# A change to a kernel

A Trainium2 kernel in raw Bass. Each change is traced through the code before it is run; then its result is given, and at the end why.

## The inputs

From the reference program:

~~~python
kernel_name = 'mk_xattn_ffn_d4_seqx_r8_a8e6a6'
~~~

The reference program's inputs, by name, type and shape:

~~~text
x: float32 [4, 512, 128]
ctx_1024: float32 [4, 77, 128]
mask_1xSxS2_ff0: float32 [1, 512, 77]
mask_BxSxS2_bk0: bool [4, 512, 77]
L0_xattn_fm_w: float32 [8, 8]
L0_xattn_fm_b: float32 [8]
L0_xattn_fc_w: float32 [128, 256]
L0_xattn_fc_b: float32 [128]
L0_ffn_Wg: float32 [128, 8]
L0_ffn_Ws1: float32 [128, 256]
L0_ffn_Ws3: float32 [128, 256]
L0_ffn_Ws2: float32 [256, 128]
L0_ffn_We1: float32 [8, 128, 256]
L0_ffn_We3: float32 [8, 128, 256]
L0_ffn_We2: float32 [8, 256, 128]
L1_xattn_Wq: float32 [128, 128]
L1_xattn_bq: float32 [128]
L1_xattn_Wk: float32 [128, 128]
L1_xattn_bk: float32 [128]
L1_xattn_Wv: float32 [128, 128]
L1_xattn_bv: float32 [128]
L1_xattn_Wo: float32 [128, 128]
L1_xattn_bo: float32 [128]
L1_ffn_gate_w: float32 [8, 128]
L1_ffn_gate_b: float32 [8]
L1_ffn_w1: float32 [8, 128, 512]
L1_ffn_b1: float32 [8, 512]
L1_ffn_w2: float32 [8, 512, 128]
L1_ffn_b2: float32 [8, 128]
L2_xattn_kernel_q: float32 [1, 1, 128, 128]
L2_xattn_kernel_k: float32 [1, 1, 128, 128]
L2_xattn_kernel_v: float32 [1, 1, 128, 128]
L2_xattn_bias_q: float32 [128]
L2_xattn_bias_k: float32 [128]
L2_xattn_bias_v: float32 [128]
L2_ffn_W1: float32 [512, 128]
L2_ffn_b1: float32 [512]
L2_ffn_W2: float32 [128, 512]
L2_ffn_b2: float32 [128]
L2_ffn_scale: float32 []
L3_xattn_Wq: float32 [128, 128]
L3_xattn_Wkv: float32 [128, 256]
L3_xattn_Wproj: float32 [128, 128]
L3_xattn_bproj: float32 [128]
L3_ffn_ln1_g: float32 [128]
L3_ffn_ln1_b: float32 [128]
L3_ffn_ln2_g: float32 [128]
L3_ffn_ln2_b: float32 [128]
L3_ffn_wq: float32 [128, 128]
L3_ffn_bq: float32 [128]
L3_ffn_wk: float32 [128, 128]
L3_ffn_bk: float32 [128]
L3_ffn_wv: float32 [128, 128]
L3_ffn_bv: float32 [128]
L3_ffn_wo: float32 [128, 128]
L3_ffn_bo: float32 [128]
L3_ffn_gate_w: float32 [128, 8]
L3_ffn_gate_b: float32 [8]
L3_ffn_w1: float32 [8, 128, 512]
L3_ffn_b1: float32 [8, 512]
L3_ffn_w2: float32 [8, 512, 128]
L3_ffn_b2: float32 [8, 128]
~~~

## The kernel

This version passes the check below. Parts that the changes do not touch are left out, as marked.

~~~python
from contextlib import ExitStack
from itertools import islice
import numpy as np
import concourse.bass as bass
from concourse import mybir
F32 = mybir.dt.float32
F32R = mybir.dt.float32r
BF16 = mybir.dt.bfloat16
U8 = mybir.dt.uint8
I32 = mybir.dt.int32
ALU = mybir.AluOpType
ACT = mybir.ActivationFunctionType
# ... lines 13 to 32 left out
    def at(self, *key):
        return self.sem, self.place[key] if Signal.sure else 0
# ... lines 35 to 41 left out
    def wait_ge(self, sem, value):
        if value and self.met.get(sem.name, 0) < value:
            self.met[sem.name] = value
            self.e.wait_ge(sem, value)
# ... lines 46 to 53 left out
class Banks:
# ... lines 55 to 63 left out
    def free(self, k):
        self.order.append(k)
# ... lines 66 to 70 left out
    def take(self, signal, *key):
# ... lines 72 to 74 left out
        self.order.append(k)
# ... lines 76 to 83 left out
def weave(*streams):
    def time(k):
        s, n = streams[k], at[k]
# ... lines 87 to 89 left out
    at, live = [0] * len(streams), set(range(len(streams)))
    while live:
        k = min(live, key=lambda i: (time(i), i))
        try:
            next(streams[k][0])
# ... lines 95 to 97 left out
def by_turns(*streams):
    live = list(streams)
# ... lines 100 to 111 left out
def program(nc, A, out):
    with ExitStack() as ctx:
        def sb(name, cols, dt=F32):
            return ctx.enter_context(nc.sbuf_tensor(name, [128, cols], dt))
        signals = []
        def signal(name, by=1):
            signals.append(Signal(ctx.enter_context(nc.semaphore(name)), by))
            return signals[-1]
        def mm(e, o, l, r, first=True, last=True):
            return e.matmul(o, l, r, start=first, stop=last, skip_group_check=True)
        PS = ctx.enter_context(nc.psum_tensor("PS", [128, 8, 512], F32))
# ... lines 123 to 133 left out
        S1 = sb("S1", 1024)
# ... lines 135 to 142 left out
        OT = sb("OT", 2048)
# ... lines 144 to 203 left out
        w1v = S1[:, :]
        b2r = S1[:, :]
        w4 = S1[:, :]
        w3 = S0[:, 0:1024]
        S2v = S2[:, :]
        KP = RB[:, 0:CK]
        VP = RB[:, 512:1024]
        QP = RB[:, 1024:2048]
        LT = RB[:, 2048:6144]
        W1x = RB[:, 6144:7168]
        W2x = RB[:, 7168:8192]
        Yb = [RB[:, 512 * b:512 * b + 512] for b in range(NB)]
        V4 = [RB[:, 2048:4096], RB[:, 4096:6144]]
        G3 = [S2[:, 0:512], S2[:, 512:1024], S0[:, 0:512], S0[:, 512:1024]]
        C3 = S2[:, 1024:1408]
        M3 = S0[:, 1024:1280]
        BS = [CT[:, 0:60], CT[:, 60:120]]
        P3 = [CT[:, 120:192], CT[:, 192:264]]
        raws3 = [V4[0][:, 0:512], V4[0][:, 512:1024]]
        xts3 = [V4[0][:, 1024:1536], V4[0][:, 1536:2048]]
        H0 = [RB[:, 512 * b:512 * b + 512] for b in range(NB)]
        raws0 = [RB[:, 2048 + 512 * n:2560 + 512 * n] for n in range(2)]
        xts0 = [RB[:, 3072 + 512 * n:3584 + 512 * n] for n in range(2)]
        G0 = [[RB[:, 4096 + 1024 * b + 512 * n:4608 + 1024 * b + 512 * n] for n in range(2)] for b in range(NB)]
        hid0 = [OT[:, 256 * n:256 * n + 256] for n in range(3)]
        hidT0 = [OT[:, 768 + 256 * n:1024 + 256 * n] for n in range(3)]
        res0 = [CX[:, 1024 + 512 * n:1536 + 512 * n] for n in range(2)]
        w0 = [S1[:, 512 + 8 * b:520 + 8 * b] for b in range(NB)]
        P0 = [S1[:, 544 + 72 * g:616 + 72 * g] for g in range(2)]
        M0 = S1[:, 688:1024]
        C0 = S0[:, 0:128 + 8 * NT0]
        T1 = S0[:, 512:1024]
        raws1 = [OT[:, 0:512], OT[:, 512:1024]]
        outs1 = [OT[:, 1024:1536], OT[:, 1536:2048]]
        xts1 = [OC[:, 0:512], OC[:, 512:1024]]
        CP = [(0, 128), (128, 128), (256, 64)]
        quads = [(512 * q, min(4, NT - 4 * q)) for q in range((NT + 3) // 4)]
        quads0 = [(g, 512 * q, min(4, NT0 - 4 * q)) for g in range(2) for q in range(Q0)]
        tiles0 = [(Q0 * g + i // 4, i % 4) for g in range(2) for i in range(NT0)]
        def v8(ap):
            return ap.rearrange("p (a b) -> p a b", b=8)
        def v4(ap):
            return ap.rearrange("p (t e) -> p t e", t=4)
        def over8(ap):
            return ap.rearrange("p (t o) -> p t o", o=1).broadcast_to((128, 4, 8))
        class Att:
            def __init__(self, vd, scale, wq, wk, wv, wo, bq, bk, bv, n0, ready, expo=False, mask=False):
                self.vd, self.scale, self.nq = vd, scale, vd // 8
                self.wq, self.wk, self.wv, self.wo, self.bq, self.bk, self.bv = wq, wk, wv, wo, bq, bk, bv
                self.n0, self.ready, self.expo, self.mask = n0, ready, expo, mask
                self.rows = [msk[:, 36 + r % 2:37 + r % 2] if expo else msk[:, 32 + r:33 + r] for r in range(4)]
                self.km = KM[n0 % 2]
        four = lambda ap: ap.rearrange("p (g c) -> p g c", g=4)
        one = lambda ap: ap.rearrange("p (c n) -> p c n", c=1)
        two = lambda ap: ap.rearrange("p (c n) -> p c n", c=2)
        r8 = 1.0 / float(np.sqrt(np.float32(8)))
        a0 = Att(16, 1.0 / float(np.sqrt(np.float32(128))), two(wv0), two(wv0), wvp, two(S0[:, 1024:1280]),
                 cols[:, 0:1], cols[:, 0:1], bv0, 0, "l0", expo=True)
        a1 = Att(8, r8, one(w1v[:, 0:128]), one(w1v[:, 128:256]), w1v[:, 256:384], one(w1v[:, 384:512]),
                 cols[:, 2:3], cols[:, 6:7], bias[0:NK, 640:768], 1, "l1")
        a3 = Att(8, float(8 ** -0.5), one(w3[:, 0:128]), one(w3[:, 128:256]), w3[:, 256:384], one(w3[:, 384:512]),
                 None, None, None, 2, "l3x", mask=True)
        class Self:
            vd, scale, ready = 8, r8, "l3s"
            wq, wk, wv, wo = w4[:, 0:128], w4[:, 128:256], w4[:, 256:384], one(w4[:, 384:512])
            bq, bk = cols[:, 17:18], cols[:, 18:19]
        a4 = Self()
        units = [(kind, b) for kind in ("l0x", "l0f", "l1x", "l2x", "l2f", "l3x") for b in range(NB)]
        att = {"l0x": a0, "l1x": a1, "l3x": a3}
        rows = {"l0x": 0, "l1x": 1, "l2f": 2, "l3x": 3}
        def queries_at(i):
            return CX[:, 2048 * (i % 2):2048 * (i % 2) + 1024].rearrange("p (c n) -> p c n", c=2)
        def outputs_at(key, r):
            if key[0] == "s" or key[0] % 2 == 0:
                return OT[:, 512 * r:512 * r + 512]
            return CX[:, 1024 + 2048 * (r // 2) + 512 * (r % 2):1536 + 2048 * (r // 2) + 512 * (r % 2)]
        ld = {n: signal("ld_" + n, 16) for n in
              ("l0", "l0b", "ctx", "c", "x0", "x1", "x2", "x3", "c2", "rb", "cb", "l0f", "l1", "l2", "zero", "zero3",
               "l1f", "l2w", "l3x", "l3f", "l1b", "l3s", "l3sel", "l2m", "c3", "c0", "zero0")}
        mq = [signal("mq0", 16), signal("mq1", 16)]
        sc1 = [signal(f"sc1{b}", 16) for b in range(NB)]
        ex = [signal("exa", 16), signal("exb", 16)]
        eo = [signal("eoa", 16), signal("eob", 16)]
        gq = [signal(f"gq{b}", 16) for b in range(NB)]
        lq = [signal("lq0", 16), signal("lq1", 16)]
        q3in = [signal(f"s3{b}", 16) for b in range(NB)]
        q3x = [signal("f30", 16), signal("f31", 16)]
        q3o = [[signal(f"o3{g}{i}", 16) for i in range(4)] for g in range(2)]
        q3g = [signal(f"g3{b}", 16) for b in range(NB)]
        q0in = [signal(f"s0{b}", 16) for b in range(NB)]
        q0x = [signal("f00", 16), signal("f01", 16)]
        q0o = [[signal(f"o0{g}{i}", 16) for i in range(2)] for g in range(2)]
        q0g = [signal(f"g0{b}", 16) for b in range(NB)]
        fin = signal("fin", 16)
        turned, projected, raw, mxT = signal("turned"), signal("projected"), signal("raw"), signal("mxT")
        scored, weighed, finT, finN, outp = signal("scored"), signal("weighed"), signal("finT"), signal("finN"), signal("outp")
        kproj, vproj, logit, up0, down0 = signal("kproj"), signal("vproj"), signal("logit"), signal("up0"), signal("down0")
        capT, capU, capD, pe2 = signal("capT"), signal("capU"), signal("capD"), signal("pe2")
        e3, e0 = signal("e3"), signal("e0")
        hT, qact, kact, kcA, expd, xone = signal("hT"), signal("qact"), signal("kact"), signal("kcA"), signal("expd"), signal("xone")
        vact, oc, aroute, silu, capA, act2, a3e = (signal("vact"), signal("oc"), signal("aroute"), signal("silu"), signal("capA"),
                                                   signal("act2"), signal("a3e"))
        mts, ots, a0e = signal("mts"), signal("ots"), signal("a0e")
        init, lnd, normed, qsplit, ksplit, kcD = signal("init"), signal("lnd"), signal("normed"), signal("qsplit"), signal("ksplit"), signal("kcD")
        rmax, mtc, vprep, otc, den_, onorm, resid = (signal("rmax"), signal("mtc"), signal("vprep"), signal("otc"), signal("den"),
                                                     signal("onorm"), signal("resid"))
        route_, glu, mixed, capV, dve2, d3e, masks, gath = (signal("route"), signal("glu"), signal("mixed"), signal("capV"), signal("dve2"),
                                                             signal("d3e"), signal("masks"), signal("gath"))
        d0e, comb = signal("d0e"), signal("comb")
        pinit, rstd, xrow = signal("pinit"), signal("rstd"), signal("xrow")
        banks = Banks(range(8))
        aslots = Banks(range(8))
        eslots = Banks(range(len(exps)))
        def x_at(i):
            kind, b = units[i]
            if kind == "l0x":
                return ld[f"x{b}"].all()
            if kind == "l1x":
                return comb.at(b)
            if kind == "l2x":
                return gath.at(b)
            return resid.at(i - 4)
        def h_free(i):
            j = i - 2
            if j < 0:
                return None, 0
            kind, b = units[j]
            if kind == "l0f":
                return up0.at(j, 1, 1)
            if kind == "l2x":
                return pe2.at(j, "q")
            if kind == "l2f":
                return pe2.at(j, "up", 3)
            return projected.at(j, att[kind].nq - 1)
        def own_free(i):
            if units[i][0] == "l0f":
                return None, 0
            return turned.at(i - 6 if i in (8, 9) else i - 2) if i >= 2 else (None, 0)
        def q_free(key, g):
            j = before.get(key[0])
            return scored.at(j, 3, 3) if j is not None else (None, 0)
        def qs_free(s):
            if s >= 3:
                return scored.at("s", s - 3, 3, 1)
            return finT.at(23, 3) if s >= 2 else scored.at(22, 3, 3)
        def ks_free(s):
            return scored.at("s", s - 3, 3, 1) if s >= 3 else scored.at(23, 3, 3)
        def half(j):
            return slice(64 * (j // 2), 64 * (j // 2) + 64)
        before = {2: 0, 3: 1, 8: 2, 9: 3, 10: 8, 11: 9, 20: 10, 21: 11, 22: 20, 23: 21}
        def mx_free(key):
            return mxT.at(before[key[0]]) if key[0] in before else init.at("mxc")
        def rt_free(key):
            if key[0] == "r":
                return route_.at("p0", 1, "slot", 2 + key[1]) if key[1] < 2 else route_.at("r", key[1] - 2, "w")
            if key[0] == "r3":
                return onorm.at(22 + key[1], 3) if key[1] < 2 else route_.at("p3", 0, "slot", key[1] - 2)
            i = key[0]
            if i < 8:
                return route_.at("p0", 0, "slot", i - 6) if i >= 6 else (None, 0)
            return route_.at("r", i - 18, "w") if i < 22 else onorm.at(i - 2, 3)
        def ot_free(key):
            if key[0] == "s":
                return finT.at(*(("s", key[1] - 1) if key[1] else (22,)), 3)
            i = key[0]
            if i in before:
                return e0.at("d", 2 * NT0 - 1) if i == 8 else q0o[1][1].all() if i == 9 else finT.at(before[i], 3)
            return ld["zero3"].all() if i == 0 else gath.at(3) if i == 20 else (None, 0)
        def oc_free(key):
            if key[0] == "s":
                return outp.at(*(("s", key[1] - 1) if key[1] else (23,)))
            i = key[0]
            return vprep.at("l0", 3) if i == 0 else capU.at(7, 3) if i == 20 else outp.at(3 if i == 8 else i - 1)
        def tensor(e, w):
            def turn(i):
                k, free = banks.take(hT, i)
                w.wait_ge(*free)
                w.wait_ge(*normed.at(i))
                w.wait_ge(*ld["c"].all())
                H = H0[units[i][1]] if units[i][0] == "l0f" else Hv[i % 2]
                for t in range(4):
                    m = e.transpose(PS[:, k, 128 * t:128 * t + 128], H[:, 128 * t:128 * t + 128], ident[:, :])
                m.then_inc(*turned(i))
                banks.hold(k)
                yield
                banks.free(k)
                yield
            def norm(i):
                return none()
            def prepare(a):
                w.wait_ge(*ld[a.ready].all())
                w.wait_ge(*ld["ctx"].all())
                if a.expo:
                    w.wait_ge(*init.at("blk"))
                for c in range(a.nq):
                    k, free = banks.take(kact, a.n0, c)
                    w.wait_ge(*free)
                    mm(e, PS[:, k, 0:CK], a.wk[:, c, :], CT[:, :]).then_inc(*kproj(a.n0, c))
                    banks.hold(k)
                    yield
                    banks.free(k)
                yield
                n = NH * a.vd
                if a.expo:
                    w.wait_ge(*init.at("wvp"))
                for b in range(NB):
                    k, free = banks.take(vprep, a.ready, b)
                    w.wait_ge(*free)
                    mm(e, PS[0:NK, k, 0:n], CT[:, NKP * b:NKP * b + NK], a.wv).then_inc(*vproj(a.ready, b))
                    banks.hold(k)
                    yield
                    banks.free(k)
            def front(i):
                kind, b = units[i]
                if kind == "l2x":
                    yield from turn(i)
                    yield from l2x_front(i)
                elif kind == "l2f":
                    yield from turn(i)
                    yield from l2f_front(i)
                else:
                    yield from cross_front(i)
            def ahead(i):
                kind, b = units[i]
                a = att[kind]
                w.wait_ge(*banks.take_at(1, hT, i))
                w.wait_ge(*normed.at(i))
                w.wait_ge(*ld["c"].all())
                for t in range(4):
                    m = e.transpose(PS[:, 1, 128 * t:128 * t + 128], Hv[i % 2][:, 128 * t:128 * t + 128], ident[:, :])
                m.then_inc(*turned(i))
                yield
                for c in range(a.nq):
                    w.wait_ge(*banks.take_at(1 - c, qact, i, c))
                    w.wait_ge(*hT.at(i))
                    w.wait_ge(*ld[a.ready].all())
# ... lines 440 to 475 left out
            def values(i, r):
# ... lines 477 to 487 left out
            def cross_back(i):
# ... lines 489 to 492 left out
                for r in range(4):
# ... lines 494 to 505 left out
                    if r:
                        values(i, r - 1)
                        yield
            def finish(a, key, fixed):
                nc2 = NH * a.vd // 128
                for j in range(4):
                    k, free = (2 + j % 2, banks.take_at(2 + j % 2, onorm, *key, j)) if fixed else banks.take(onorm, *key, j)
                    w.wait_ge(*free)
                    w.wait_ge(*(ots if key[0] == "s" else otc).at(*key, 3))
                    for hg in range(4):
                        m = e.transpose(PS[:, k, 128 * hg:128 * hg + 128], outputs_at(key, hg)[:, 128 * j:128 * j + 128], ident[:, :])
                    m.then_inc(*finT(*key, j))
# ... lines 518 to 535 left out
            def tail(i):
                kind, b = units[i]
                if kind in att:
                    values(i, 3)
# ... lines 540 to 806 left out
            def first(s):
                b, g = s // 4, s % 4
                w.wait_ge(*pinit.at("sel"))
                for n, (N, done) in enumerate(((QN[b % 2], qact), (KNv[b % 2], kact))):
                    k, free = banks.take(done, "s", s)
                    w.wait_ge(*free)
                    w.wait_ge(*qsplit.at("n", b, n))
                    mm(e, PS[:, k, :], SELm[:, 2 * n, g, :], N[0], True, False)
                    mm(e, PS[:, k, :], SELm[:, 2 * n + 1, g, :], N[1], False, True).then_inc(*(kproj if n else projected)("s", s))
                    yield from idle(3 if n else 2)
# ... lines 817 to 847 left out
            def fourth(s):
                b, g, par = s // 4, s % 4, s // 4 % 2
                vv = V4[par].rearrange("p (c h k) -> p c h k", c=4, h=16)
                w.wait_ge(*banks.take_at(7, ots, "s", b, g))
# ... lines 852 to 865 left out
            def tail4(b):
                return finish(a4, ("s", b), False)
# ... lines 868 to 990 left out
            order(norm, ahead, front, back, tail, prepare, route, capacity, l2_prepare, self_norms, first, second, maxima, third, fourth, tail4,
                  route3, place3, experts3, gather3, gate, shared, place0, experts0, gather0, hook)
        def scalar(e, w):
            def turn(i):
# ... lines 995 to 997 left out
                e.activation(HTv[i % 2], PS[:, banks.of(hT, i), :], ACT.Copy).then_inc(*hT(i))
# ... lines 999 to 1001 left out
            def prepare(a):
                for c in range(a.nq):
# ... lines 1004 to 1012 left out
                    elif a.bk is None:
                        e.activation(EK[c], P, ACT.Copy).then_inc(*kact(a.n0, c))
# ... lines 1015 to 1021 left out
                    for r in range(1, 4 // a.nq, 2):
                        r += c * 4 // a.nq
                        m = e.activation(a.km[:, :, r, :], EK[c][:, :, 0:NK], ACT.Copy, scale=a.rows[r])
# ... lines 1025 to 1047 left out
            def ahead(i):
# ... lines 1049 to 1052 left out
                e.activation(HTv[i % 2], PS[:, 1, :], ACT.Copy).then_inc(*hT(i))
                yield
                for c in range(a.nq):
# ... lines 1056 to 1061 left out
                    elif a.bq is None:
                        e.activation(Q[:, c, :], P, ACT.Copy).then_inc(*qact(i, c))
# ... lines 1064 to 1111 left out
            def finish(a, key):
                nc2 = NH * a.vd // 128
                yield from idle(4)
                for c in range(nc2):
                    w.wait_ge(*finN.at(*key, c))
                    w.wait_ge(*oc_free(key))
                    e.activation(OC[:, 512 * c:512 * c + 512], PS[:, banks.of(oc, *key, c), :], ACT.Copy).then_inc(*oc(*key, c))
# ... lines 1119 to 1145 left out
            def experts0():
                def turn0(q):
# ... lines 1148 to 1151 left out
                    e.activation(xts0[q % 2][:, 0:128 * n], PS[:, banks.of(a0e, "x", q), 0:128 * n], ACT.Copy).then_inc(*a0e("x", q))
                def up(i):
                    w.wait_ge(*e0.at("u", i))
                    w.wait_ge(*(e0.at("m", i - 3) if i >= 3 else finT.at(2, 3)))
                    e.activation(hid0[i % 3], PS[:, banks.of(d0e, "h", i), 0:256], ACT.Silu).then_inc(*a0e("s", i))
                    yield
                def middle(i):
                    if i % 2:
                        w.wait_ge(*e0.at("m", i))
                        w.wait_ge(*(e0.at("d", i - 3) if i >= 3 else finT.at(2, 3)))
                        e.activation(hidT0[i % 3], PS[:, banks.of(a0e, "m", i), 0:256], ACT.Copy).then_inc(*a0e("m", i))
                    yield
                def down(i):
# ... lines 1165 to 1167 left out
                    if t == n - 1 and q % 2 == 0:
                        w.wait_ge(*e0.at("d", i))
                        w.wait_ge(*o0_free(q))
                        e.activation(res0[q % 2][:, 0:128 * n], PS[:, 6, 0:128 * n], ACT.Copy).then_inc(*a0e("o", q))
# ... lines 1172 to 1174 left out
            def route(b):
# ... lines 1176 to 1178 left out
                e.activation(T1, PS[:, banks.of(aroute, b, "T"), :], ACT.Copy).then_inc(*aroute(b, "T"))
# ... lines 1180 to 1186 left out
                    for c in range(4):
                        if c % 2 == 0:
                            P = slot[(4 * x + c) % 8]
                            w.wait_ge(*(capD.at(x - 2) if x >= 2 else weighed.at(11, 3)))
                            w.wait_ge(*capU.at(x, c))
                            w.wait_ge(*ld["l2"].all())
                            e.activation(P[:, 0:CAP], PS[:, banks.of(capA, "m", x, c), 0:CAP], ACT.Relu,
                                         bias=b1t[:, 4 * x + c:4 * x + c + 1], scale=1.0).then_inc(*capA("m", x, c))
                        yield
                yield
                yield from up(0)
                for x in range(8):
                    if x < 7:
                        yield
                        yield from up(x + 1)
                    yield
            def l2_prepare():
                w.wait_ge(*pe2.at("k"))
                w.wait_ge(*capD.at(7))
                w.wait_ge(*ld["cb"].all())
                e.activation(KP, PS[:, banks.of(act2, "k"), 0:CK], ACT.Relu, bias=cols[:, 11:12], scale=1.0).then_inc(*act2("k"))
                yield
            def self_norms(b):
                yield from idle(9)
                w.wait_ge(*turned.at("s", b))
                w.wait_ge(*(projected.at("n", b - 2, 1) if b >= 2 else projected.at(22 + b, 0)))
                w.wait_ge(*ld["cb"].all())
                e.activation(HTv[b % 2], PS[:, banks.of(hT, "s", b), :], ACT.Identity, bias=cols[:, 26:27],
                             scale=cols[:, 25:26]).then_inc(*hT("s", b))
                yield from idle(2)
                for n, (N, bias_) in enumerate(((QN[b % 2], a4.bq), (KNv[b % 2], a4.bk))):
                    w.wait_ge(*projected.at("n", b, n))
                    if b == 1:
                        w.wait_ge(*finT.at(23, 3))
                        w.wait_ge(*scored.at(23, 3, 3))
                    elif b >= 2:
                        w.wait_ge(*(kproj if n else projected).at("s", 4 * b - 5))
                    e.activation(N[0], PS[:, banks.of(qsplit, "n", b, n), :], ACT.Identity, bias=bias_, scale=1.0).then_inc(*qact("n", b, n))
                    yield
            def first(s):
                yield
                w.wait_ge(*projected.at("s", s))
                w.wait_ge(*qs_free(s))
                e.activation(QS[s % 3], PS[:, banks.of(qact, "s", s), :], ACT.Copy).then_inc(*qact("s", s))
                yield from idle(2)
                w.wait_ge(*kproj.at("s", s))
                w.wait_ge(*ks_free(s))
                for n in range(2):
                    e.activation(KS[s % 3][n], PS[:, banks.of(kact, "s", s), :], ACT.Identity, bias=msk[:, 44 + n:45 + n],
                                 scale=msk[:, 42 + n:43 + n]).then_inc(*kact("s", s))
                    yield
            def second(s):
                yield from idle(8)
            def maxima(s):
                w.wait_ge(*mxT.at("s", s))
                w.wait_ge(*(mq[s % 2].at("s", s - 2) if s >= 2 else scored.at(23, 3, 3)))
                e.activation(MTs[s % 2][0:16, :], PS[0:16, banks.of(mts, "s", s), 0:128], ACT.Copy).then_inc(*mts("s", s))
                yield
            def third(s):
                for c in range(4):
                    for p2 in range(2):
                        p, free = eslots.take(weighed, "s", s, c, p2)
                        w.wait_ge(*free)
                        w.wait_ge(*scored.at("s", s, c, p2))
                        k = banks.of(expd, "s", s, c, p2)
                        e.activation(exps[p].rearrange("p (a n) -> p a n", a=2), PS[:, k:k + 2, :], ACT.Exp, bias=0.0,
                                     scale=a4.scale).then_inc(*expd("s", s, c, p2))
                        yield
            def fourth(s):
                b, g = s // 4, s % 4
                yield from idle(8)
                w.wait_ge(*weighed.at("s", s, 3))
                w.wait_ge(*ot_free(("s", b)))
                e.activation(OT[:, 512 * g:512 * g + 512], PS[:, 7, :], ACT.Copy).then_inc(*ots("s", b, g))
                yield
            def tail4(b):
                return finish(a4, ("s", b))
            def route3(b):
                yield from idle(5)
                w.wait_ge(*e3.at("T", b))
                if b:
                    w.wait_ge(*e3.at("logit", b - 1))
                e.activation(slot[9], PS[:, banks.of(a3e, b, "T"), :], ACT.Identity, bias=cols[:, 28:29], scale=cols[:, 27:28]).then_inc(*a3e(b, "T"))
                yield from idle(11)
                w.wait_ge(*e3.at("w", b))
                if b >= 2:
                    w.wait_ge(*outp.at(23))
                e.activation(G3[b][0:8, :], PS[0:8, banks.of(a3e, b, "w"), :], ACT.Copy).then_inc(*a3e(b, "w"))
                yield from idle(2)
            def place3(g):
                yield from idle(14)
            def experts3(g):
                def turn3(q):
                    yield
                    n = quads[q][1]
                    w.wait_ge(*e3.at("x", g, q))
                    w.wait_ge(*x3_free(g, q))
                    e.activation(xts3[q % 2][:, 0:128 * n], PS[:, banks.of(a3e, g, "x", q), 0:128 * n], ACT.Identity,
                                 bias=cols[:, 28:29], scale=cols[:, 27:28]).then_inc(*a3e(g, "x", q))
                def up(i):
                    if i % 2 == 0:
                        w.wait_ge(*e3.at("u", g, i))
                        w.wait_ge(*p3_free(g, "m", i))
                        e.activation(slot[i % 3], PS[:, banks.of(a3e, g, "u", i), :], ACT.Copy).then_inc(*a3e(g, "u", i))
                    yield
                def middle(i):
                    if i % 2:
                        w.wait_ge(*e3.at("m", g, i))
                        w.wait_ge(*p3_free(g, "d", i))
                        w.wait_ge(*route_.at("p3", g, "bias"))
                        k = banks.of(a3e, g, "m", i)
                        for c in range(4):
                            m = e.activation(slot[3 + i % 3][:, 128 * c:128 * c + 128], PS[:, k, 128 * c:128 * c + 128], ACT.Relu,
                                             bias=BS[g][:, 4 * i + c:4 * i + c + 1], scale=1.0)
                        m.then_inc(*a3e(g, "m", i))
                    yield
                def down(i):
                    yield
                    q, t = i // 4, i % 4
                    n = quads[q][1]
                    if t == n - 1 and q % 2 == 0:
                        w.wait_ge(*e3.at("d", g, i))
                        w.wait_ge(*o3_free(g, q))
                        e.activation(slot[6 + q % 2][:, 0:128 * n], PS[:, banks.of(a3e, g, "o", q), 0:128 * n], ACT.Copy).then_inc(*a3e(g, "o", q))
                yield from turn3(0)
                yield from expert_steps(up, turn3, middle, down)
            def gather3(b):
                return none()
            order(norm, ahead, front, back, tail, prepare, route, capacity, l2_prepare, self_norms, first, second, maxima, third, fourth, tail4,
                  route3, place3, experts3, gather3, gate, shared, place0, experts0, gather0, lambda *a: None)
        def vector(e, w):
            def layernorm(src, dst, par, key, ready, free):
                s6 = st[:, 24 * par:24 * par + 24]
                s2 = mv[:, 8 * par:8 * par + 8].rearrange("p (t c) -> p t c", t=4)
                var, inv = ve[:, 8 * par:8 * par + 4], ve[:, 8 * par + 4:8 * par + 8]
                w.wait_ge(*ready)
                for t in range(4):
                    m = e.bn_stats(s6[:, 6 * t:6 * t + 6], src[:, 128 * t:128 * t + 128])
                m.then_inc(*lnd(*key, "s"))
                yield
                w.wait_ge(*lnd.at(*key, "s"))
                for t in range(4):
                    m = e.bn_aggr(s2[:, t, :], s6[:, 6 * t:6 * t + 6])
                m.then_inc(*lnd(*key, "a"))
                w.wait_ge(*lnd.at(*key, "a"))
                e.tensor_scalar(var, s2[:, :, 1], EPS, None, ALU.add).then_inc(*lnd(*key, "v"))
# ... lines 1333 to 1340 left out
            def norm(i):
                kind, b = units[i]
                if kind == "l2x":
                    G = OT[:, 512 * b:512 * b + 512]
# ... lines 1345 to 1460 left out
            def values(i, r):
                w.wait_ge(*weighed.at(i, r))
                w.wait_ge(*ot_free((i,)))
# ... lines 1464 to 1468 left out
                e.tensor_copy(outputs_at((i,), r), PS[:, 0, :]).then_inc(*otc(i, r))
            def cross_back(i):
                for r in range(4):
                    yield
                    if r:
                        values(i, r - 1)
                        yield
            def finish(a, key, par, dst, row, x1=None):
                vd, nc2 = a.vd, NH * a.vd // 128
                for j in range(4):
                    O = PS[:, banks.of(onorm, *key, j), :].rearrange("p (h c) -> p h c", c=32)
                    R = den[:, 64 * par + 16 * j:64 * par + 16 * j + 16]
                    w.wait_ge(*finT.at(*key, j))
# ... lines 1482 to 1501 left out
            def tail(i):
# ... lines 1503 to 1505 left out
                values(i, 3)
# ... lines 1507 to 1629 left out
            def experts0():
# ... lines 1631 to 1637 left out
                def middle(i):
                    if i % 2 == 0:
                        w.wait_ge(*e0.at("m", i))
                        w.wait_ge(*(e0.at("d", i - 3) if i >= 3 else finT.at(2, 3)))
# ... lines 1642 to 1730 left out
            def capacity():
# ... lines 1732 to 1745 left out
                def down(x):
# ... lines 1747 to 1750 left out
                    w.wait_ge(*(eo[x % 2].at(x - 2) if x >= 2 else finT.at(11, 3)))
# ... lines 1752 to 1792 left out
            def first(s):
                yield from idle(5)
# ... lines 1795 to 1809 left out
            def tail4(b):
                return finish(a4, ("s", b), b % 2, Yb[b], xrow.at("y", b))
# ... lines 1812 to 1949 left out
            e.memset(OT[:, :], 0.0).then_inc(*init("ot"))
# ... lines 1951 to 1970 left out
            order(norm, ahead, front, back, tail, prepare, route, capacity, l2_prepare, self_norms, first, second, maxima, third, fourth, tail4,
                  route3, place3, experts3, gather3, gate, shared, place0, experts0, gather0, hook)
        def gpsimd(e, w):
# ... lines 1974 to 1985 left out
            def gather(b):
# ... lines 1987 to 1990 left out
                for t in range(4):
                    c = 512 * b + 128 * t
                    e.indirect_dma_start(OT[:, c:c + 128], None, dout,
# ... lines 1994 to 2021 left out
            def tail4(b):
                yield from idle(6)
                w.wait_ge(*resid.at("s", b))
                e.tensor_tensor(Xb[b], Xb[b], Yb[b], ALU.add).then_inc(*xrow("f", b))
# ... lines 2026 to 2083 left out
            order(norm, nothing, nothing, nothing, nothing, nothing, route, nothing, nothing, self_norms, nothing, nothing, nothing, nothing, nothing, tail4,
                  route3, place3, nothing, gather3, nothing, nothing, place0, nothing, gather0, hook)
        def sync(e, w):
# ... lines 2087 to 2106 left out
            def capacity():
                def fetch(x):
                    for q in sc1:
                        w.wait_ge(*q.all())
                    w.wait_ge(*(capT.at(x - 2) if x >= 2 else finT.at(11, 3)))
# ... lines 2112 to 2237 left out
            load("l1", S1[:, 0:512], A["l1_w"])
# ... lines 2239 to 2244 left out
            for i in range(2):
                z = d0[i].rearrange("(p t) d -> p (t d)", p=128)
                load("zero0", z[:, 0:2048], OT[:, 0:2048])
                load("zero0", z[:, 2048:128 * NT0], OT[:, 0:128 * NT0 - 2048])
            for i in range(2):
                load("zero", dbuf[1280 * i:1280 * i + 1280, :].rearrange("(p t) d -> p (t d)", p=128), OT[:, 0:1280])
            for i in range(2):
                load("zero3", d3[i].rearrange("(p t) d -> p (t d)", p=128), OT[:, 0:128 * NT])
# ... lines 2253 to 2265 left out
        def o0_free(q):
            return q0o[(q - 2) // Q0][q % 2].at(q - 2) if q >= 2 else finT.at(3, 3)
# ... lines 2268 to 2279 left out
        def place_at(i):
            return sum(1 for _ in islice(tiles0, i)) + sum(1 for q, t in tiles0[:i] if t == 1 and q + 1 < len(quads0)) + 1 + max(i - 1, 0) + max(i - 2, 0)
# ... lines 2282 to 2291 left out
        def order(norm, ahead, front, back, tail, prepare, route, capacity, l2_prepare, self_norms, first, second, maxima, third, fourth, tail4,
                  route3, place3, experts3, gather3, gate, shared, place0, experts0, gather0, hook):
            FRONT = {"l2x": 3, "l2f": 6}
            BACK = {"l2x": 3, "l2f": 5}
            RING = {8: [4, 5], 9: [1], 12: range(8), 20: [4, 5, 6, 7], 21: [1]}
            def cross(i):
                return 0 <= i < 24 and units[i][0] in att
            def run(i, *more, norm_at=(0.1, 0.3, 0.32, 0.5, 0.55), ahead_at=(0.62, 0.78, 0.84)):
                if i in RING:
                    hook("banks", RING[i])
                first = i in (0, 8, 12, 20)
                streams = []
                if cross(i) and first:
                    streams.append((ahead(i), [0.0, 0.01, 0.02]))
                if i < 24:
                    streams.append((front(i), [0.03, 0.25, 0.5, 0.75, 0.95] if cross(i) else FRONT[units[i][0]]))
                if cross(i - 1) and i != 12:
                    streams.append((back(i - 1), [0.06, 0.31, 0.38, 0.56, 0.63, 0.81, 0.88]))
                elif i not in (0, 8, 12):
                    n = BACK[units[i - 1][0]]
                    streams.append((back(i - 1), 2 * n, 0.05) if i == 20 else (back(i - 1), n, 0.2))
                if cross(i - 2) and i not in (12, 13):
                    streams.append((tail(i - 2), [0.12] + [0.15 + 0.05 * n if i >= 10 and i <= 12 else 0.4 + 0.07 * n for n in range(8)]))
                if i < 23 and i != 11:
                    streams.append((norm(i + 1), list(norm_at)))
                    if cross(i + 1) and not i + 1 in (8, 20):
                        streams.append((ahead(i + 1), list(ahead_at)))
                weave(*streams, *more)
            weave((prepare(a0), 7), (norm(0), 5))
            for i in range(4):
                run(i)
            gate_at = lambda t, n=1.0: [t + n * x for x in (0.0, 0.04, 0.14, 0.17, 0.18, 0.19, 0.2, 0.21, 0.22, 0.23, 0.24, 0.25, 0.26, 0.27, 0.28,
                                                            0.29, 0.48, 0.52)]
            hook("banks", [1])
            weave((back(3), [0.06, 0.31, 0.38, 0.56, 0.63, 0.81, 0.88]), (tail(2), [0.12] + [0.4 + 0.07 * n for n in range(8)]),
                  (norm(5), [0.01, 0.06, 0.07, 0.2, 0.25]), (gate(0), gate_at(0.03, 0.9)), (gate(1), gate_at(0.51, 0.85)))
            hook("l0f0")
            hook("banks", [1, 4, 5, 6, 7])
            weave((place0(0), [0.0, 0.02, 0.06, 0.1, 0.12, 0.13, 0.2, 0.27, 0.34, 0.41, 0.48, 0.85, 0.9]),
                  (tail(3), [0.04 + 0.05 * n for n in range(9)]), (norm(6), [0.03, 0.06, 0.065, 0.18, 0.2]), (gate(2), gate_at(0.35)),
                  (shared(0), [0.05, 0.12, 0.22]), (shared(1), [0.28, 0.38, 0.6]), (norm(7), [0.52, 0.55, 0.56, 0.75, 0.78]))
            tiles = experts0()
            part = lambda a, b: (islice(tiles, place_at(b) - place_at(a) if b < 2 * NT0 else None), place_at(b) - place_at(a))
            hook("banks", range(6))
            weave(part(0, 23), (gate(3), gate_at(0.02, 0.3)), (shared(2), [0.25, 0.28, 0.36]), (shared(3), [0.6, 0.65, 0.75]),
                  (place0(1), [0.22, 0.24, 0.26, 0.28, 0.3] + [0.31 + 0.05 * n for n in range(8)]))
            second_rows = gather0(1)
            weave(part(23, 36), (gather0(0), [0.2, 0.25, 0.3, 0.35, 0.8]), (prepare(a1), 6),
                  (islice(second_rows, 4), [0.45, 0.5, 0.55, 0.9]), (norm(8), [0.81, 0.84, 0.85, 0.97, 0.98]))
            run(8, part(36, 46), (second_rows, [0.28, 0.3]), norm_at=(0.32, 0.37, 0.38, 0.56, 0.6))
            run(9, (gather0(2), [0.01, 0.02, 0.03, 0.04, 0.45]), (gather0(3), [0.06, 0.07, 0.57, 0.58, 0.98]),
                norm_at=(0.5, 0.55, 0.56, 0.75, 0.8), ahead_at=(0.85, 0.93))
            hook("l1x0")
            run(10, (route(0), 20, 0.4))
            run(11, (route(1), 20, 0.4))
            weave((back(11), [0.06, 0.31, 0.38, 0.56, 0.63, 0.81, 0.88]), (tail(10), [0.05 * n for n in range(9)]), (route(2), 20, 0.45))
            hook("banks", range(8))
            weave((tail(11), 1))
            hook("l1x")
            weave((route(3), 1))
            weave((capacity(), 1))
            hook("capacity")
            hook("gather")
            hook("l2m")
            hook("masks")
            weave((norm(12), 6), (l2_prepare(), 6), (prepare(a3), 6))
            for i in range(12, 24):
                run(i)
                hook({21: "l3x1"}.get(i, ""))
            weave((back(23), [0.06, 0.31, 0.38, 0.56, 0.63, 0.81, 0.88]), (tail(22), [0.05 * n for n in range(9)]), (self_norms(0), 20))
            hook("self")
            scores, values = {}, {}
            for i in range(19):
# ... lines 2365 to 2397 stand in the diff
            hook("experts3")
            def last_route():
                yield from tail4(3)
                yield from route3(3)
                yield from place3(1)
            weave((experts3(0), 60), (last_route(), 75))
            weave((experts3(1), 60), (by_turns(gather3(0), gather3(1)), 12, 0.4))
            weave((by_turns(gather3(2), gather3(3)), 1))
        for engine in (tensor, scalar, vector, gpsimd, sync):
            engine(Blank(), Waits(Blank()))
        for s in signals:
            s.again()
        banks.again()
        aslots.again()
        eslots.again()
        Signal.sure = True
        with nc.Block() as block:
            @block.sync
            def _(e):
                sync(e, Waits(e))
            @block.gpsimd
            def _(e):
                gpsimd(e, Waits(e))
            @block.scalar
            def _(e):
                scalar(e, Waits(e))
            @block.vector
            def _(e):
                vector(e, Waits(e))
            @block.tensor
            def _(e):
                tensor(e, Waits(e))
        Signal.sure = False
def kernel(**inputs):
    import numpy as _np
    import concourse.bacc as _bacc
    from concourse import mybir as _mybir
    from concourse.bass_utils import run_bass_kernel_spmd as _run
    I = {k: _np.asarray(v) for k, v in inputs.items()}
    rows = lambda v: _np.broadcast_to(v.reshape(1, -1), (128, v.size))
    msk = _np.zeros((128, 48), _np.float32)
    part = _np.arange(128) % 32
    for n in range(4):
        msk[:, 32 + n], msk[:, 38 + n] = part // 8 == n, -1.0 * (part == n)
    for n in range(2):
        msk[:, 36 + n] = part // 16 == n
    for n in range(2):
        msk[:, 42 + n] = _np.arange(128) // 32 % 2 == n
        msk[:, 44 + n] = -1.0 * (part == 24) * msk[:, 42 + n]
    sel = _np.zeros((4, 4, 128, 128), _np.float32)
    for g in range(4):
        for j in range(4):
            for k, places in enumerate(((0, 2), (1,), (0, 1), (2,))):
                for n in places:
                    for d in range(8):
                        sel[k, g, 32 * g + 8 * j + d, 32 * j + 8 * n + d] = 1.0
    place8 = _np.arange(128).reshape(4, 4, 8).transpose(1, 0, 2).ravel()
    place16 = _np.arange(256).reshape(2, 4, 2, 16).transpose(0, 2, 1, 3).ravel()
    def plain(v):
        return _np.pad(v.reshape(128, 1), ((0, 0), (0, 3)))
    block = _np.zeros((16, 8, 16, 2, 8), _np.float32)
    for i in range(16):
        block[i, :, i, 0, :], block[i, :, i, 1, :] = 1.0, -1.0
    sign = _np.repeat(_np.tile(_np.array([1.0, -1.0], _np.float32), 128), 8)
    C = {
        "x": I["x"], "ctxT": _np.pad(I["ctx_1024"].transpose(2, 0, 1), ((0, 0), (0, 0), (0, 1))).reshape(128, CK),
        "c_ident": _np.eye(128, dtype=_np.float32), "c_mask": msk,
        "l0_pack": _np.concatenate([_np.tile(I["L0_xattn_fm_w"].T, (16, 1)), block.reshape(128, 256),
                                    I["L0_xattn_fc_w"].T[place16].reshape(2, 128, 128).transpose(1, 0, 2).reshape(128, 256)], 1),
        "c_tri": _np.triu(_np.ones((128, 128), _np.float32)),
# ... lines 2468 to 2511 left out
~~~

## The check

Each version is built for the chip and then run in the instruction-level simulator with its race detector on. The run must end, and the outputs must be finite and agree with the reference within bounds. A version can fail by a data race, a semaphore race, a deadlock, NaN or inf, wrong values, a read of memory that it has not written, or a refusal by the build. The simulator fills memory that was never written with NaN and refuses most reads of bytes that still belong to an earlier tile. The race detector takes semaphore waits and drains, with what follows from them, as order. Queue order serves between TensorE's matmuls and transposes, except in the row-tile case below; on another engine it does not order a compute instruction's write after an earlier compute instruction's read, whatever the distance. It also counts as data races, when nothing orders them, two engines on one PSUM bank and 32-partition quadrant, reads included; two matmuls from different row tiles of one tiling mode into one bank and quadrant; and two Pool instructions in which different Q7 cores both read or both write the same 16 partitions, the cores being counted from each operand's start partition. A wait on an engine's compute instruction covers its earlier compute instructions. Most reads of SBUF or PSUM bytes last written under another tensor's name are refused, padding included.

## Change 1, to the kernel above

~~~diff
--- before.py
+++ after.py
@@ -2365,33 +2365,34 @@
                 b, g = i // 4, i % 4
                 streams = []
                 if i < 16:
-                    streams.append((first(i), [0.4, 0.45, 0.5, 0.55, 0.61]))
+                    streams.append((first(i), [0.29, 0.34, 0.39, 0.45, 0.51]))
                 if 1 <= i <= 16:
                     streams.append((second(i - 1), [0.01 + 0.122 * n for n in range(8)]))
                 if 2 <= i <= 17:
                     streams.append((maxima(i - 2), [0.07]))
                     scores[i], values[i] = third(i - 2), fourth(i - 2)
                     streams.append((islice(scores[i], 5), [0.4 + 0.125 * n for n in range(5)]))
-                    streams.append((islice(values[i], 4), [0.66, 0.78, 0.91, 0.97]))
+                    streams.append((islice(values[i], 4), [0.7, 0.8, 0.91, 0.99]))
                 if i >= 3:
                     streams.append((scores[i - 1], [0.025 + 0.125 * n for n in range(4)]))
-                    streams.append((values[i - 1], [0.16, 0.28, 0.41, 0.53, 0.6]))
+                    streams.append((values[i - 1], [0.16, 0.26, 0.41, 0.49, 0.53]))
                 if i == 0:
                     streams.append((tail(23), 36))
                 if i >= 7 and g == 3:
-                    streams.append((tail4((i - 7) // 4), [0.12, 0.2, 0.28, 0.36, 0.7, 0.84, 0.9]))
+                    end = tail4((i - 7) // 4)
+                    streams.append((islice(end, 5), [0.56, 0.64, 0.72, 0.8, 0.88]))
+                if i >= 8 and g == 0:
+                    streams.append((end, [0.16, 0.22]))
                 if g == 1 and b < 3:
                     norms = self_norms(b + 1)
                     streams.append((islice(norms, 4), [0.1, 0.25, 0.4, 0.6]))
                 if g == 2 and b < 3:
-                    streams.append((islice(norms, 8), [0.05, 0.2, 0.35, 0.5, 0.74, 0.8, 0.88, 0.98]))
-                if g == 3 and b < 3:
-                    streams.append((norms, [0.1, 0.15]))
+                    streams.append((norms, [0.05, 0.2, 0.3, 0.42, 0.57, 0.62, 0.68, 0.78, 0.89]))
                 if i in (8, 12, 16):
                     routing = route3((i - 8) // 4)
-                    streams.append((islice(routing, 14), [0.0, 0.1, 0.14, 0.24, 0.35, 0.36, 0.7, 0.74, 0.78, 0.82, 0.86, 0.9, 0.94, 0.98]))
+                    streams.append((islice(routing, 14), [0.3, 0.4, 0.44, 0.54, 0.62, 0.63, 0.74, 0.75, 0.79, 0.83, 0.87, 0.91, 0.95, 0.99]))
                 if i in (9, 13, 17):
-                    streams.append((routing, [0.12, 0.16, 0.22, 0.33, 0.36]))
+                    streams.append((routing, [0.14, 0.2, 0.24, 0.6, 0.63]))
                 if i == 14:
                     streams.append((place3(0), 20))
                 weave(*streams)
~~~

### Trace

1. The diff is one hunk inside the `for i in range(19)` loop of `order`. It changes only the weave times and the slicing of the generators; no buffer, shape or semaphore is added.
- `first(i)` moves from 0.4..0.61 to 0.29..0.51 (QS, KS, ring banks).
- The head of `values[i]` moves to 0.7..0.99. Its remainder moves from ending at 0.6 to ending at 0.53 (bank 7, OT, `ots`).
- `tail4(b)` is split: five steps at 0.56..0.88 of trip 4b+7, the rest at 0.16, 0.22 of trip 4b+8 (OT, OC, `finT`, `finN`, `outp`, `resid`).
- `self_norms(b+1)` now finishes in the g == 2 trip instead of g == 3 (HTv, QN, KNv).
- `route3` moves from 0.0.. to 0.3.., with its remainder ending at 0.63 (`slot[9]`, G3, RT).

2. Mapping of trips. `values[i]` is `fourth(i - 2)`. Its first 4 steps run in trip i and the rest in trip i+1. So `fourth(s)` ends in trip s+3. On ScalarE it is `idle(8)` and then the copy into `OT[:, 512*g:...]`, followed by `ots("s", b, g)`. Four idles fall in trip s+2, four in trip s+3, and the copy is the fifth step of the remainder: time 0.6 before, 0.53 now.
For b=0: `fourth(3)` copies in trip 6, `fourth(4)` in trip 7, `fourth(5)` in trip 8.
The loop starts `tail4` at i = 7, 11, 15, for b = 0, 1, 2. `tail4(3)` is left to `last_route`. The remainder `end` runs at i = 8, 12, 16, each directly after a trip that defined it, so the name is always bound.

3. Does `tail4(0)` find its inputs? TensorE `finish` waits `ots.at("s", 0, 3)`, which `fourth(3)` raised in trip 6. That is earlier in every queue, so this check closes.

4. Does the OT overwrite now meet the transposes in a cycle? ScalarE `fourth(4)` (b=1, g=0) does
`w.wait_ge(*ot_free(("s", b)))`
and `ot_free` returns `finT.at("s", 0, 3)`, the fourth group of transposes of `tail4(0)`.
- Before: the TensorE steps j=0..3 sat at 0.12, 0.2, 0.28, 0.36 of trip 7, and the ScalarE wait at 0.6. The producer came first.
- Now: the ScalarE wait sits at 0.53 of trip 7. The transposes sit at 0.56, 0.64, 0.72, 0.8, taking one step per j. The matching `idle(4)` in the ScalarE `finish` supports that count.
The body of `time` in `weave` is left out. The printed `min(live, key=lambda i: (time(i), i))` takes the smallest time first. So ScalarE stops at its 0.53 position until TensorE has issued its 0.8 position.

5. What does TensorE need from ScalarE between 0.53 and 0.8 of trip 7? The Trainium skill (PSUM — Partial Sum Buffer) states that the ScalarE queue is strict FIFO and that matmuls start and complete in program order. Nothing behind the stopped wait on ScalarE runs, and TensorE cannot pass one of its own waits. The streams of trip 7 are:
- `first(7)`: TensorE matmuls with `idle(2)` and `idle(3)`. ScalarE copies at steps 2, 4 and 5 approximately, times up to 0.51, all before 0.53. These do not block.
- `second(6)`: score matmuls at 0.01 + 0.122n, that is 0.498, 0.62, 0.742, 0.864 for n=4..7.
- `third(5)`: the first five Exp at 0.4, 0.525, 0.65, 0.775, 0.9.
- `fourth(5)` head: TensorE at 0.7, 0.8, 0.91, 0.99.

6. The head of `fourth(5)`. Its first step on TensorE, at 0.7, is
`w.wait_ge(*banks.take_at(7, ots, "s", b, g))`.
Bank 7 is a single accumulator that ScalarE empties with `e.activation(OT[...], PS[:, 7, :], ACT.Copy).then_inc(*ots("s", b, g))`. The body of `take_at` is left out. Its result is passed to `wait_ge` with the signal of the reader, in the same way that `take` returns `free`. The previous holder of bank 7 registered `ots("s", 1, 0)` in `fourth(4)`. TensorE at 0.7 of trip 7 therefore waits for `ots("s", 1, 0)`, and that increment sits on the copy behind the wait of step 4.

7. The cycle in trip 7:
- ScalarE at 0.53 waits `finT("s", 0, 3)`.
- `finT("s", 0, 3)` is on the TensorE transpose at 0.8, and even j=2 at 0.72 comes after 0.7.
- TensorE at 0.7 waits `ots("s", 1, 0)`.
- `ots("s", 1, 0)` is raised only by the ScalarE copy at 0.53.
If `finish` on TensorE yielded once per j, j=3 is the fourth step at 0.8. With more yields per j it would come later still. For j=3 to precede 0.7, all four j would have to fit in two steps, which disagrees with `idle(4)` on ScalarE. Neither engine can advance.

8. A second path. The eight score matmuls of `second(s)` each fill a bank pair, `PS[:, k:k + 2, :]`, which `expd` frees. The Exp steps at 0.65 and 0.775 of trip 7 are behind the stopped wait. The score matmuls at 0.62 and 0.742 need pairs to be released, with at most eight banks and bank 7 in use. The body of `second` is left out, so this path is likely but not counted.

9. Could something fail before trip 7? Trips 0 to 6 see `first`, `values` and `self_norms` moved.
- `first(4)` waits `qsplit.at("n", 1, n)`. For n = 1 that signal now comes from trip 2 instead of trip 3, which is earlier than trip 4.
- `self_norms(1)` waits `finT.at(23, 3)` and `scored.at(23, 3, 3)`, both from trip 0 or before.
- `self_norms(2)` in trips 5 and 6 overwrites `QN[0]` and `KNv[0]` after `projected/kproj.at("s", 3)`, raised in trip 3. The wait orders the write after the last read.
- `first(s)` on ScalarE writes `QS[s % 3]` after `scored.at("s", s-3, 3, 1)`. `second(s-3)` ran in trip s-2, so moving to 0.34 is harmless.
- `fourth(0)` waits `finT.at(22, 3)`, produced before the loop.
- The TensorE head at 0.7 follows the ScalarE copy at 0.53 of the same trip, in the right direction.
The ring `banks` assignment changes with the order. The bodies of `Banks` are left out, and both passes run the same order.

10. Later places. `route3(0)` starts at 0.3 of trip 8, after `end` at 0.16 and 0.22, so the residual of `tail4(0)` precedes it. On GpSimd, `tail4` is `idle(6)` and then the add, the seventh step in trip 8. Trips 11 and 15 repeat the pattern of step 7 with b=1 and b=2. Execution should not reach them.

11. Weighing. No buffer, shape or compute instruction is added, so the build should accept the kernel; raw Bass fixes each queue order as woven. Trips 0 to 6 keep their waits in a satisfiable direction. In trip 7 the ScalarE wait on `finT("s", 0, 3)` now precedes the TensorE wait on bank 7, which precedes that transpose. The cycle holds on every schedule. The forecast is a deadlock in trip 7.

Verdict before the run: it deadlocks (chance of passing: 4 in 100).

### Result

The version deadlocked.

~~~text
DeadlockException: Deadlock detected!
simulate(): machine quiescent with 21 timeline(s) still parked — deadlock:
  core 0 I-10024: parked on SemWait { wait: SyncWait { sync_type: semaphore, id: 210, ant_name: Some("ots"), wait_mode: sem_ge_imm, wait_value: Some(5), wait_reg: None }, receive_overhead_ns: 12 }
  core 0 I-2005: parked on SemWait { wait: SyncWait { sync_type: semaphore, id: 182, ant_name: Some("finT"), wait_mode: sem_ge_imm, wait_value: Some(52), wait_reg: None }, receive_overhead_ns: 8 }
  core 0 I-253: parked on SemWait { wait: SyncWait { sync_type: semaphore, id: 209, ant_name: Some("mts"), wait_mode: sem_ge_imm, wait_value: Some(7), wait_reg: None }, receive_overhead_ns: 0 }
  core 0 I-4640: parked on SemWait { wait: SyncWait { sync_type: semaphore, id: 182, ant_name: Some("finT"), wait_mode: sem_ge_imm, wait_value: Some(51), wait_reg: None }, receive_overhead_ns: 7 }
[cut]
~~~

## Trying a fix

Step 7 already found it. `ots` 5 is `ots("s", 1, 0)`, wanted by TensorE at 0.7. With 48 counts from twelve cross units, `finT` 52 is `("s", 0, 3)`, wanted by ScalarE at 0.53, and 51 is `("s", 0, 2)`, at 0.72. The message is cut.

~~~diff
--- before.py
+++ after.py
@@ -2381,5 +2381,5 @@
                 if i >= 7 and g == 3:
                     end = tail4((i - 7) // 4)
-                    streams.append((islice(end, 5), [0.56, 0.64, 0.72, 0.8, 0.88]))
+                    streams.append((islice(end, 5), [0.2, 0.28, 0.36, 0.44, 0.88]))
                 if i >= 8 and g == 0:
                     streams.append((end, [0.16, 0.22]))
~~~

The fourth transpose group moves to 0.44, before the 0.53 copy that waits for it and the 0.7 bank wait. The last of its OT inputs dates from the previous trip, and the same line serves trips 11 and 15. The split and every other new time stay. The ring takes now interleave with `first`, and the left-out bodies of `finish` and `Banks` may hide a second cycle. Trips from 8 onward are untested, but their printed waits look satisfiable. Chance of passing: 80 in 100.

The patched version passed the check.

The patched version passed. That bears out the cycle: with all four transpose groups of `tail4` ahead of TensorE's own bank 7 wait at 0.7, ScalarE's wait at 0.53 can be met. They need not stand before 0.53 for that, since ScalarE may wait for them; a place between 0.53 and 0.7 was not tried. It was not run on a chip. The patch cures the fault and adds no wait. It gives up the later place of the first four `tail4` steps; the split, 0.88 and the steps of the next trip stay. The same line mends trips 11 and 15. The forecast's second cycle in left-out bodies was a guess, and none appeared.

## Why change 1 failed

The rule comes from the code: `weave` fixes each engine's queue order, and a wait cannot be met by an increment that stands behind a wait depending on it.

Before the change the fourth transpose group stood at 0.36 of trip 7, ahead of the ScalarE wait at 0.6 and the bank 7 take at 0.66.

A chip would hang too (not run): the Trainium skill (Debugging Trainium Hangs) lists unsatisfiable semaphore waits as a cause.

The trace in hindsight. Steps 8 and 9 named the wrong producer of `scored`, without effect on the verdict. Step 8 had `second(s)` fill the bank pairs that `expd` frees. `second(s)` ends in trip s+1 and the first Exp of `third(s)` comes in trip s+2, so eight pairs would have to be held at once, sixteen banks of the eight in `PS`. Those matmuls fit TensorE `third(s)`, whose body is left out. Step 9 therefore dated `scored.at("s", s - 3, 3, 1)` too early: ScalarE `third(s-3)` ends in trip s itself, its eighth step at 0.275, shortly before the `QS` copy at 0.34. Step 5's list of the streams of trip 7 is incomplete: it leaves out `maxima(5)` at 0.07 and the remainder of `third(4)`, whose times end at 0.4, besides the `fourth(4)` and `tail4(0)` of step 4. The two stand before 0.53, so this had no effect either.

Step 7 decided it, from steps 4 and 6. Those rested on left-out bodies: `time` in `weave`, `take_at`, `idle` and the yields of TensorE `finish`. The values in the message support the guesses. Step 8's second path was not the one met: TensorE reached the `ots` wait at 0.7, so the score step at 0.62 did not block. The patched version does not test that path, since the transposes now precede ScalarE's wait at 0.53. `mts` 7 belongs to `maxima(6)` in trip 8, behind the stopped ScalarE.

To carry over. When a change moves steps in a hand-woven issue order, take each wait between engines where the wait, its producer or a wait ahead of the producer has moved, and check whether the producer's engine first waits, directly or through other engines, on an increment queued behind that wait.
